# A change to a kernel

A Trainium2 kernel in raw Bass. Each change is traced through the code before it is run; then its result is given, and at the end why.

## The inputs

From the reference program:

~~~python
kernel_name = 'mk_decoder_preln_d1_seqx_r4_e2fa70'
~~~

The reference program's inputs, by name, type and shape:

~~~text
x: float32 [32, 128, 512]
ctx_512: float32 [32, 128, 128]
L0_attn_Wr: float32 [512, 512]
L0_attn_br: float32 [512]
L0_attn_Wk: float32 [512, 512]
L0_attn_bk: float32 [512]
L0_attn_Wv: float32 [512, 512]
L0_attn_bv: float32 [512]
L0_attn_Wg: float32 [512, 512]
L0_attn_bg: float32 [512]
L0_attn_Wo: float32 [512, 512]
L0_attn_bo: float32 [512]
L0_attn_ln_g: float32 [512]
L0_attn_ln_b: float32 [512]
L0_attn_maa_k: float32 [512]
L0_attn_maa_v: float32 [512]
L0_attn_maa_r: float32 [512]
L0_attn_maa_g: float32 [512]
L0_attn_time_decay: float32 [32]
L0_attn_time_faaaa: float32 [32]
L0_ffn_ln_w: float32 [512]
L0_ffn_ln_b: float32 [512]
L0_ffn_W1: float32 [2048, 512]
L0_ffn_b1: float32 [2048]
L0_ffn_W2: float32 [512, 2048]
L0_ffn_b2: float32 [512]
~~~

## The kernel

This version passes the check below. Parts that the changes do not touch are left out, as marked.

~~~python
from contextlib import ExitStack
import numpy as np
import concourse.bass as bass
from concourse import mybir
F32 = mybir.dt.float32
BF16 = mybir.dt.bfloat16
I16 = mybir.dt.int16
U16 = mybir.dt.uint16
I8 = mybir.dt.int8
ALU = mybir.AluOpType
ACT = mybir.ActivationFunctionType
AX_X = mybir.AxisListType.X
P = 128
NSEQ = 32
T = 128
C = 512
KT = C // P
H = 32
D = C // H
NKV = 8
GQ = H // NKV
# ... lines 22 to 27 stand in the diff
BLK = 32
EPS = 1e-5
# ... lines 30 to 35 left out
UNSCALE = 2.0 ** -10
TABLE_EXP = "natural_log_exp_and_others"
TABLE_GELU = "gelu_apprx_tanh_and_others"
R_WEIGHTS = ("Wv", "Wk", "Wr", "Wg", "Wo")
COLUMNS = ("bv", "bk", "br", "bg", "ln_g", "ln_b", "maa_v", "maa_k", "maa_r", "maa_g")
ROWS = ("bo", "ffn_ln_w", "ffn_ln_b", "b2")
def build(nc, x, ctx_in, weights, w12, columns, rows, heads, b1, masks_in, out):
    with ExitStack() as ctx:
        def sb(name, shape, dtype=F32):
            return ctx.enter_context(nc.sbuf_tensor(name, shape, dtype))
        named = {}
        def sem(name):
            if name not in named:
                named[name] = ctx.enter_context(nc.semaphore(name))
            return named[name]
        rt = ctx.enter_context(nc.psum_tensor("rt", [P, 4 * 512], F32))
        bank_a, bank_b, bank_o, bank_y = (ctx.enter_context(nc.psum_tensor(f"bank_{k}", [P, 512], F32)) for k in "aboy")
        def rtb(g):
            return rt[:, g * 512:(g + 1) * 512]
        wt = {k: sb(f"w_{k}", [P, KT, C]) for k in R_WEIGHTS}
        w1q = sb("w1q", [P, FT, KT, P], BF16)
        w2q = sb("w2q", [P, FT, C], BF16)
        masks = sb("masks", [P, 3 * P + 6 * HALF + 2])
        ident, headmean, centre = (masks[:, i * P:(i + 1) * P] for i in range(3))
        minus_dist, on_diagonal = (masks[:, 3 * P + i * 3 * HALF:3 * P + (i + 1) * 3 * HALF] for i in range(2))
        parity = masks[:, 3 * P + 6 * HALF:]
# ... lines 62 to 72 left out
        b1row = sb("b1row", [P, FF])
        xin = [sb(f"xin{i}", [P, C]) for i in range(3)]
# ... lines 75 to 78 left out
        shift = {k: sb(f"shift_{k}", [P, 2]) for k in "qxf"}
        xT = sb("xT", [P, KT, T + 1])
# ... lines 81 to 86 stand in the diff
        rT = sb("rT", [P, KT, T])
        rz = sb("rz", [P, KT, 4, HALF])
        att = sb("att", [P, 4, 2, 3, HALF])
        yT = sb("yT", [P, KT, T])
        gh = sb("gh", [P, KT, T])
        gt = sb("gt", [P, KT, T])
        x1 = [sb(f"x1_{i}", [P, C]) for i in range(2)]
        context = [sb(f"context{i}", [P, 3, 2 * P]) for i in range(2)]
        kv = [t[:, 0, :].rearrange("p (h c) -> p h c", c=2 * D) for t in context]
        kx, kd = ([t[:, k, :].rearrange("p (i t) -> p i t", i=2) for t in context] for k in (1, 2))
        xq = sb("xq", [P, GQ, NKV * D])
# ... lines 98 to 101 left out
        pT = sb("pT", [P, 4, GQ * T])
        oT = sb("oT", [P, GQ, T])
        odense = sb("odense", [P, GQ, T])
        oden = sb("oden", [P, T])
        rden = sb("rden", [P, H])
        x2 = [sb(f"x2_{i}", [P, C]) for i in range(3)]
        a_bf = [sb(f"a{i}", [P, C], BF16) for i in range(2)]
        hw = sb("hw", [P, C])
        hz = sb("hz", [P, 2 * C], BF16)
        h_bf = hz[:, 0:C]
        zo = sb("zo", [P, 2 * C], BF16)
        z_bf, o_bf = [hz[:, C:2 * C], zo[:, 0:C]], zo[:, C:2 * C]
        hqT = sb("hqT", [P, KT, T], BF16)
# ... lines 115 to 120 stand in the diff
        sizes = (("h", 16), ("g0", 32), ("g1", 32))
        amax = {k: sb(f"amax_{k}", [P, n]) for k, n in sizes}
        unit, pow2 = ({k: sb(f"{name}_{k}", [P, n, 2], BF16) for k, n in sizes} for name in ("unit", "pow2"))
        wv_rows = pT[:, :, :].rearrange("p g n -> p (g n)")
# ... lines 125 to 132 left out
        def in_pairs(ap):
            return ap.rearrange("p (b k two) -> p b k two", k=BLK // 2, two=2)
        def pair_per_block(ap, nb):
            return ap[:, :, :].unsqueeze(2).to_broadcast([P, nb, BLK // 2, 2])
        def heads4(ap):
            return ap.rearrange("p (h t) -> p h t", h=4)
# ... lines 139 to 150 left out
        def _(e):
# ... lines 152 to 155 left out
            def load(name):
                dst, src = once[name]
# ... lines 158 to 195 left out
                    e.wait_ge(sem("pe_dT"), n)
                e.dma_start(oden[D * i:D * i + D, :], src[D:P:32, :, :].rearrange("g j t -> g (j t)")).then_inc(sem(f"sp_oden{i}"), 16)
            def even_sums(n):
                e.wait_ge(sem("act_oT0"), n + 1)
                sums_gathered(n, 0, odense)
            def odd_outputs(n):
                e.wait_ge(sem("act_oT1"), n + 1)
                sums_gathered(n, 1, oT)
                e.wait_ge(sem("sp_oden0"), 16 * (n + 1))
                for g in range(4):
                    e.dma_start(odense[32 * g + D:32 * g + 32, :, :], oT[32 * g:32 * g + D, :, :]).then_inc(sem("sp_odense"), 16)
# ... lines 207 to 211 left out
            def w12_turned(n):
                e.wait_ge(sem("dve_w_q"), n + 1)
                k, half = n // 2 % 4, n % 2
                if n < 8:
                    dst = w1q[:, 4 * k + 2 * half:4 * k + 2 * half + 2, :, :].rearrange("p m k n -> p (m k) n")
                else:
                    dst = w2q[:, 8 * half:8 * half + 8, k * P:(k + 1) * P]
                e.dma_start(dst, wq[n % 2], transpose=True).then_inc(sem(f"sp_wT{n % 2}"), 16)
            def hidden_turned(n):
                e.wait_ge(sem("dve_hq"), n + 1)
                if n:
                    for j in range(4):
                        e.wait_ge(sem(f"pe_z{j}"), n)
                e.dma_start(hqT[:, :, :], h_bf, transpose=True).then_inc(sem("sp_hqT"), 16)
            def gelu_turned(n, i):
                e.wait_ge(sem(f"dve_gq{i}"), n + 1)
                if n:
                    e.wait_ge(sem(f"pe_down{i}"), n)
# ... lines 230 to 236 stand in the diff
                    e.wait_ge(sem(f"sp_out{i}"), 16 * len(range(i, NSEQ, 3)))
# ... lines 238 to 245 left out
            load("Wk")
# ... lines 247 to 613 left out
            hidden_turned(29)
            gelu_turned(28, 0)
            even_sums(30)
            gelu_turned(28, 1)
            odd_outputs(30)
            queries_spread(31)
            maxima_to_rows(31)
# ... lines 621 to 635 stand in the diff
        @block.tensor
        def _(e):
            def turn_x(n):
                e.wait_ge(sem("act_xn"), n + 1)
                for c in range(KT):
                    done = e.transpose(bank_o[:, c * P:(c + 1) * P], xn[:, c * P:(c + 1) * P], ident[:, :])
                done.then_inc(sem("pe_xT"), 1)
            def centre_values():
                e.wait_ge(sem("sp_Wv"), 16)
                e.wait_ge(sem("sp_masks"), 16)
                e.wait_ge(sem("sp_columns"), 16)
                for f in range(KT):
                    for c in range(KT):
                        at = f * C + c * P
# ... lines 650 to 670 left out
            def scores_r(n, i):
# ... lines 672 to 676 left out
                for mm in range(2):
                    m = 2 * i + mm
                    for side, keys, q0, q1 in pieces:
                        for g in range(4):
                            rows32 = slice(32 * g, 32 * g + 32)
                            at = (3 * mm + q0 % 3) * HALF
# ... lines 683 to 686 left out
            def values_r(n, i):
# ... lines 688 to 692 left out
                for mm in range(2):
# ... lines 694 to 697 left out
                    for a in range(2):
                        for g in range(4):
                            at = a * H * D + 2 * D * (4 * m + g)
# ... lines 701 to 706 left out
                    e.wait_ge(sem("sp_masks"), 16)
# ... lines 708 to 730 left out
            def turn_maxima(n):
                e.wait_ge(sem("dve_mx0"), n + 1)
                e.wait_ge(sem("dve_mx1"), n + 1)
                e.transpose(bank_o[:, 0:P], negm[:, :], ident[:, :]).then_inc(sem("pe_mT"), 1)
            def scores_x(n, i):
                e.wait_ge(sem("sp_neg"), 16 * (n + 1))
                for g in range(4):
                    rows32 = slice(32 * g, 32 * g + 32)
                    done = e.matmul(rtb(g), kx[n % 2][rows32, i, :], qx[rows32, i, :, :], start=True, stop=True)
# ... lines 740 to 747 stand in the diff
                for i in range(2):
                    e.wait_ge(sem(f"sp_oden{i}"), 16 * (n + 1))
                e.transpose(bank_o[:, 0:P], oden[:, :], ident[:, :]).then_inc(sem("pe_dT"), 1)
            def turn_out(n):
                e.wait_ge(sem("sp_odense"), 64 * (n + 1))
# ... lines 753 to 760 stand in the diff
                for c in range(KT):
                    done = e.matmul(bank[:, :], hqT[:, c, :], w1q[:, 4 * j:4 * j + 4, c, :],
# ... lines 763 to 773 stand in the diff
                e.wait_ge(sem("pool_zeros"), 1)
# ... lines 775 to 830 left out
            e.wait_ge(sem("act_oT0"), 1)
            values_x(0, 1)
            scores_r(2, 0)
            e.wait_ge(sem("act_oT1"), 1)
# ... lines 835 to 841 left out
            e.wait_ge(sem("dve_rd"), 1)
# ... lines 843 to 851 left out
            e.wait_ge(sem("dve_nm"), 1)
# ... lines 853 to 868 left out
            e.wait_ge(sem("act_oT0"), 2)
# ... lines 870 to 874 left out
            e.wait_ge(sem("act_oT1"), 2)
# ... lines 876 to 878 left out
            e.wait_ge(sem("dve_ze1"), 1)
            up(0, 3, bank_b)
            scores_max(2, 1)
            e.wait_ge(sem("dve_rd"), 2)
            turn_x(4)
            e.wait_ge(sem("dve_ze0"), 1)
# ... lines 885 to 891 left out
            e.wait_ge(sem("dve_ze3"), 1)
# ... lines 893 to 895 left out
            e.wait_ge(sem("dve_nm"), 2)
            turn_maxima(2)
            e.wait_ge(sem("dve_ze2"), 1)
# ... lines 899 to 918 left out
            e.wait_ge(sem("act_oT0"), 3)
# ... lines 920 to 926 left out
            e.wait_ge(sem("dve_ze1"), 2)
            up(1, 3, bank_b)
            e.wait_ge(sem("act_oT1"), 3)
            turn_sums(2)
            scores_max(3, 1)
            e.wait_ge(sem("dve_ze0"), 2)
# ... lines 933 to 935 left out
            e.wait_ge(sem("dve_rd"), 3)
# ... lines 937 to 941 left out
            e.wait_ge(sem("dve_ze3"), 2)
# ... lines 943 to 945 left out
            e.wait_ge(sem("dve_nm"), 3)
            turn_maxima(3)
            e.wait_ge(sem("dve_ze2"), 2)
# ... lines 949 to 963 left out
            e.wait_ge(sem("act_ex1"), 4)
            scores_r(5, 0)
            e.wait_ge(sem("act_oT0"), 4)
# ... lines 967 to 969 left out
            e.wait_ge(sem("act_oT1"), 4)
# ... lines 971 to 976 left out
            e.wait_ge(sem("dve_ze0"), 3)
# ... lines 978 to 980 left out
            e.wait_ge(sem("dve_ze1"), 3)
# ... lines 982 to 984 left out
            e.wait_ge(sem("dve_rd"), 4)
            turn_out(3)
            e.wait_ge(sem("dve_ze3"), 3)
# ... lines 988 to 990 left out
            e.wait_ge(sem("dve_ze2"), 3)
# ... lines 992 to 994 left out
            e.wait_ge(sem("dve_nm"), 4)
# ... lines 996 to 1013 left out
            e.wait_ge(sem("act_ex1"), 5)
            scores_r(6, 0)
            e.wait_ge(sem("act_oT0"), 5)
            values_x(4, 1)
            up(3, 1, bank_b)
            e.wait_ge(sem("act_oT1"), 5)
# ... lines 1020 to 1027 left out
            e.wait_ge(sem("dve_ze1"), 4)
# ... lines 1029 to 1032 left out
            e.wait_ge(sem("dve_ze0"), 4)
            up(3, 2, bank_a)
            e.wait_ge(sem("dve_rd"), 5)
            turn_out(4)
            e.wait_ge(sem("dve_ze3"), 4)
# ... lines 1038 to 1040 left out
            e.wait_ge(sem("dve_ze2"), 4)
# ... lines 1042 to 1044 left out
            e.wait_ge(sem("dve_nm"), 5)
# ... lines 1046 to 1067 left out
            e.wait_ge(sem("act_oT0"), 6)
            values_x(5, 1)
            scores_r(7, 0)
            e.wait_ge(sem("dve_ze1"), 5)
            up(4, 3, bank_b)
            e.wait_ge(sem("act_oT1"), 6)
# ... lines 1074 to 1078 left out
            e.wait_ge(sem("dve_ze0"), 5)
# ... lines 1080 to 1084 left out
            e.wait_ge(sem("dve_rd"), 6)
            turn_out(5)
            e.wait_ge(sem("dve_ze3"), 5)
# ... lines 1088 to 1090 left out
            e.wait_ge(sem("dve_ze2"), 5)
# ... lines 1092 to 1094 left out
            e.wait_ge(sem("dve_nm"), 6)
# ... lines 1096 to 1117 left out
            e.wait_ge(sem("act_oT0"), 7)
# ... lines 1119 to 1123 left out
            e.wait_ge(sem("dve_ze1"), 6)
# ... lines 1125 to 1127 left out
            e.wait_ge(sem("dve_ze0"), 6)
            up(5, 2, bank_a)
            e.wait_ge(sem("act_oT1"), 7)
            turn_x(9)
            scores_max(7, 1)
            e.wait_ge(sem("dve_ze3"), 6)
# ... lines 1134 to 1138 left out
            e.wait_ge(sem("dve_rd"), 7)
            turn_out(6)
            e.wait_ge(sem("dve_ze2"), 6)
# ... lines 1142 to 1144 left out
            e.wait_ge(sem("dve_nm"), 7)
# ... lines 1146 to 1167 left out
            e.wait_ge(sem("act_oT0"), 8)
            values_x(7, 1)
            scores_r(9, 0)
            e.wait_ge(sem("dve_ze0"), 7)
# ... lines 1172 to 1175 left out
            e.wait_ge(sem("act_oT1"), 8)
# ... lines 1177 to 1179 left out
            e.wait_ge(sem("dve_ze1"), 7)
            up(6, 3, bank_b)
            e.wait_ge(sem("dve_rd"), 8)
# ... lines 1183 to 1186 left out
            e.wait_ge(sem("dve_ze3"), 7)
# ... lines 1188 to 1190 left out
            e.wait_ge(sem("dve_ze2"), 7)
# ... lines 1192 to 1194 left out
            e.wait_ge(sem("dve_nm"), 8)
# ... lines 1196 to 1217 left out
            e.wait_ge(sem("act_ex1"), 9)
            scores_r(10, 0)
            e.wait_ge(sem("act_oT0"), 9)
# ... lines 1221 to 1224 left out
            e.wait_ge(sem("dve_ze0"), 8)
# ... lines 1226 to 1228 left out
            e.wait_ge(sem("act_oT1"), 9)
            turn_sums(8)
            e.wait_ge(sem("dve_ze1"), 8)
            up(7, 3, bank_b)
            e.wait_ge(sem("dve_rd"), 9)
# ... lines 1234 to 1237 left out
            e.wait_ge(sem("dve_ze3"), 8)
# ... lines 1239 to 1241 left out
            e.wait_ge(sem("dve_ze2"), 8)
# ... lines 1243 to 1245 left out
            e.wait_ge(sem("dve_nm"), 9)
# ... lines 1247 to 1267 left out
            e.wait_ge(sem("dve_ze1"), 9)
            up(8, 3, bank_b)
            e.wait_ge(sem("act_oT0"), 10)
# ... lines 1271 to 1275 left out
            e.wait_ge(sem("act_oT1"), 10)
# ... lines 1277 to 1279 left out
            e.wait_ge(sem("dve_ze0"), 9)
            up(8, 2, bank_a)
            e.wait_ge(sem("dve_rd"), 10)
# ... lines 1283 to 1286 left out
            e.wait_ge(sem("dve_ze3"), 9)
# ... lines 1288 to 1290 left out
            e.wait_ge(sem("dve_ze2"), 9)
# ... lines 1292 to 1294 left out
            e.wait_ge(sem("dve_nm"), 10)
# ... lines 1296 to 1316 left out
            e.wait_ge(sem("act_oT0"), 11)
            values_x(10, 1)
            scores_r(12, 0)
            e.wait_ge(sem("dve_ze1"), 10)
# ... lines 1321 to 1323 left out
            e.wait_ge(sem("dve_ze0"), 10)
            up(9, 2, bank_a)
            e.wait_ge(sem("act_oT1"), 11)
# ... lines 1327 to 1329 left out
            e.wait_ge(sem("dve_rd"), 11)
# ... lines 1331 to 1335 left out
            e.wait_ge(sem("dve_ze3"), 10)
# ... lines 1337 to 1339 left out
            e.wait_ge(sem("dve_ze2"), 10)
# ... lines 1341 to 1343 left out
            e.wait_ge(sem("dve_nm"), 11)
# ... lines 1345 to 1365 left out
            e.wait_ge(sem("act_oT0"), 12)
# ... lines 1367 to 1370 left out
            e.wait_ge(sem("dve_ze1"), 11)
# ... lines 1372 to 1374 left out
                e.wait_ge(sem("act_oT1"), n - 2)
# ... lines 1376 to 1378 left out
                e.wait_ge(sem("dve_ze0"), n - 3)
                up(n - 4, 2, bank_a)
                e.wait_ge(sem("dve_rd"), n - 2)
# ... lines 1382 to 1385 left out
                e.wait_ge(sem("dve_ze3"), n - 3)
# ... lines 1387 to 1389 left out
                e.wait_ge(sem("dve_ze2"), n - 3)
# ... lines 1391 to 1393 left out
                e.wait_ge(sem("dve_nm"), n - 2)
# ... lines 1395 to 1415 left out
                e.wait_ge(sem("act_oT0"), n - 1)
                values_x(n - 2, 1)
                scores_r(n, 0)
                e.wait_ge(sem("dve_ze1"), n - 2)
# ... lines 1420 to 1422 left out
            e.wait_ge(sem("act_oT1"), 24)
# ... lines 1424 to 1429 left out
            e.wait_ge(sem("dve_ze0"), 23)
            up(22, 2, bank_a)
            scores_max(24, 1)
            e.wait_ge(sem("dve_rd"), 24)
            turn_out(23)
            e.wait_ge(sem("dve_ze3"), 23)
# ... lines 1436 to 1438 left out
            e.wait_ge(sem("dve_ze2"), 23)
# ... lines 1440 to 1442 left out
            e.wait_ge(sem("dve_nm"), 24)
# ... lines 1444 to 1464 left out
            e.wait_ge(sem("act_ex1"), 25)
            scores_r(26, 0)
            e.wait_ge(sem("act_oT0"), 25)
            values_x(24, 1)
            e.wait_ge(sem("dve_ze1"), 24)
# ... lines 1470 to 1475 left out
            e.wait_ge(sem("dve_ze0"), 24)
            up(23, 2, bank_a)
            e.wait_ge(sem("act_oT1"), 25)
            turn_sums(24)
            scores_max(25, 1)
            e.wait_ge(sem("dve_rd"), 25)
            turn_x(27)
            e.wait_ge(sem("dve_ze3"), 24)
# ... lines 1484 to 1492 left out
            e.wait_ge(sem("dve_nm"), 25)
            turn_maxima(25)
            e.wait_ge(sem("dve_ze2"), 24)
# ... lines 1496 to 1509 left out
            e.wait_ge(sem("act_oT0"), 26)
# ... lines 1511 to 1519 left out
            e.wait_ge(sem("act_oT1"), 26)
            turn_sums(25)
            scores_max(26, 1)
            e.wait_ge(sem("dve_ze1"), 25)
            up(24, 3, bank_b)
            e.wait_ge(sem("dve_ze0"), 25)
# ... lines 1526 to 1531 left out
            e.wait_ge(sem("dve_rd"), 26)
            turn_x(28)
            e.wait_ge(sem("dve_ze3"), 25)
# ... lines 1535 to 1539 left out
            e.wait_ge(sem("dve_nm"), 26)
# ... lines 1541 to 1764 left out
            e.wait_ge(sem("dve_ze1"), 30)
            up(29, 3, bank_b)
            e.wait_ge(sem("dve_rd"), 31)
            turn_maxima(31)
            e.wait_ge(sem("act_neg"), 32)
            turn_out(30)
            scores_x(31, 0)
            e.wait_ge(sem("dve_nm"), 31)
# ... lines 1773 to 1776 left out
            e.wait_ge(sem("act_oT0"), 32)
            values_x(31, 1)
# ... lines 1779 to 1807 stand in the diff
            def norm_stats(name, src):
                e.bn_stats(stats[name][:, :], src).then_inc(sem(f"dve_mv_{name}"), 1)
            def norm_mv(name, n):
# ... lines 1811 to 1815 left out
                if name != "g":
                    e.wait_ge(sem(f"dve_mv_{name}"), 3 * n + 2)
                    e.tensor_scalar(shift[name][:, 0:1], mv[name][:, 0:1], -1.0, None,
                                    ALU.mult).then_inc(sem(f"dve_mv_{name}"), 1)
# ... lines 1820 to 1822 left out
            def stats_x(n):
# ... lines 1824 to 1830 stand in the diff
                norm_stats("g", a_bf[n % 2][:, :])
# ... lines 1832 to 1834 left out
            def mixed(n, name):
# ... lines 1836 to 1838 left out
                for c in range(KT):
                    done = e.scalar_tensor_tensor(mix[name][:, c, :], xx[:, c, :], col[f"maa_{name}"][:, c:c + 1],
                                                  xT[:, c, 1:T + 1], ALU.mult, ALU.add)
# ... lines 1842 to 1871 left out
            def gated_y(n):
                e.wait_ge(sem("dve_yz"), n + 1)
                e.tensor_tensor(yT[:, :, :], yT[:, :, :], gh[:, :, :], ALU.add).then_inc(sem("dve_yT"), 1)
            def first_sum(n):
                e.wait_ge(sem("pe_out"), n + 1)
                e.wait_ge(sem("pool_xb"), n + 1)
                if n >= 2:
                    e.wait_ge(sem("pool_x2"), n - 1)
                e.tensor_tensor(x1[n % 2][:, :], bank_y[:, :], xin[n % 3][:, :], ALU.add).then_inc(sem("dve_x1"), 1)
            def maxima(n, i):
# ... lines 1882 to 1884 left out
                e.tensor_reduce(negm[:, 0:H].rearrange("p (g a j) -> p g j a", g=4, a=2)[:, :, 2 * i:2 * i + 2, :],
                                rt[:, :].rearrange("p (g j a s) -> p g j a s", g=4, j=2, a=2), AX_X, ALU.max,
                                negate=True).then_inc(sem(f"dve_mx{i}"), 1)
            def denominators(n):
# ... lines 1889 to 1905 stand in the diff
                    e.wait_ge(sem("sp_rows"), 16 * 4)
                    e.wait_ge(sem("sp_wT1"), turned(15))
                e.scalar_tensor_tensor(hw[:, :], a_bf[n % 2][:, :], mv["g"][:, 0:1], row["ffn_ln_w"][:, :],
                                       ALU.subtract, ALU.mult).then_inc(sem("dve_hchain"), 1)
            def hidden(n):
                e.wait_ge(sem("dve_hchain"), 5 * n + 1)
                e.wait_ge(sem("act_rs_g"), 2 * n + 2)
                if n:
                    e.wait_ge(sem("sp_hqT"), 16 * n)
                else:
                    e.wait_ge(sem("sp_wT0"), turned(14))
                e.scalar_tensor_tensor(h_bf, hw[:, :], rstd["g"][:, 0:1], row["ffn_ln_b"][:, :],
                                       ALU.mult, ALU.add).then_inc(sem("dve_hchain"), 1)
            def block_max(key, src, after, n, name):
                e.wait_ge(sem(after), n)
                e.tensor_reduce(amax[key][:, :], blocks(src), AX_X, ALU.max,
                                apply_absolute_value=True).then_inc(sem(name), 1)
# ... lines 1923 to 1932 left out
            def hidden_max(n):
                block_max("h", h_bf, "dve_hchain", 5 * n + 2, "dve_hchain")
# ... lines 1935 to 1937 left out
            def hidden_scale(n):
                e.wait_ge(sem("dve_hchain"), 5 * n + 5)
                e.tensor_tensor(in_pairs(h_bf.bitcast(I16)), in_pairs(h_bf), pair_per_block(unit["h"], 16),
                                ALU.mult).then_inc(sem("dve_hint"), 1)
            def hidden_quantised(n):
                e.wait_ge(sem("dve_hint"), n + 1)
                e.scalar_tensor_tensor(blocks(h_bf), blocks(h_bf.bitcast(I16)), MOST, per_block(pow2["h"], 16),
# ... lines 1945 to 1973 stand in the diff
                    e.wait_ge(sem("dve_res"), n)
                    e.wait_ge(sem("pool_y"), n)
                e.scalar_tensor_tensor(o_bf, bank_y[:, :], UNSCALE, row["b2"][:, :], ALU.mult,
                                       ALU.add).then_inc(sem("dve_o"), 1)
            def residual(n):
                e.wait_ge(sem("dve_o"), n + 1)
# ... lines 1980 to 1985 stand in the diff
                e.tensor_reduce(amax[key][:, :], blocks(wst[n % 2]), AX_X, ALU.max,
# ... lines 1987 to 1989 left out
            def w12_quantise(n):
# ... lines 1991 to 1993 left out
                e.tensor_tensor(in_pairs(wq[n % 2]), in_pairs(w_int[n % 2]), pair_per_block(pow2[f"g{n % 2}"], 32),
                                ALU.mult).then_inc(sem("dve_w_q"), 1)
            def distances(i):
                e.wait_ge(sem("dve_rate"), 1)
                e.wait_ge(sem("sp_masks"), 16)
                e.tensor_tensor(squares_of(wm[:, i, :, :, :, :]), by_kind(minus_dist), by_head(rate, i), ALU.mult).then_inc(sem(f"dve_distance{i}"), 1)
            def bonus_added(i):
                e.wait_ge(sem(f"act_wm{i}"), 1)
                e.wait_ge(sem("pool_diagonal"), i + 1)
                half = wm[:, i, :, :, :, :].rearrange("p g m k t -> p (g m k t)")
# ... lines 2004 to 3385 left out
            second_out(29)
            residual(29)
            up_out(30, 0, bank_a)
            denominators(31)
# ... lines 3390 to 3395 stand in the diff
            up_out(30, 3, bank_b)
# ... lines 3397 to 3405 left out
            gelu_max(30, 1)
# ... lines 3407 to 3430 stand in the diff
                per = 2 if name == "g" else 3
                e.wait_ge(sem(f"dve_mv_{name}"), per * n + 2)
# ... lines 3433 to 3436 left out
            def rstd_exp(name, n):
                per = 2 if name == "g" else 3
                e.wait_ge(sem(f"act_rs_{name}"), per * n + 1)
                e.activation(rstd[name][:, :], logv[name][:, :], ACT.Exp, scale=-0.5).then_inc(sem(f"act_rs_{name}"), 1)
# ... lines 3441 to 3513 left out
            def head_rstd(n):
                e.wait_ge(sem("act_expv"), 2 * n + 1)
                e.activation(yT[:, :, :], yT[:, :, :], ACT.Exp, scale=-0.5).then_inc(sem("act_expv"), 1)
            def queries_x(n):
# ... lines 3518 to 3522 left out
                e.activation(qdense[:, :, :], heads4(rtb(0)), ACT.Copy).then_inc(sem("act_qdense"), 1)
            def maxima_turned(n):
                e.wait_ge(sem("pe_mT"), n + 1)
                if n:
                    e.wait_ge(sem("sp_neg"), 16 * n)
# ... lines 3528 to 3538 stand in the diff
                if n:
                    e.wait_ge(sem("pe_ot"), n)
                    e.wait_ge(sem("sp_oden0"), 16 * n)
                    e.wait_ge(sem("sp_odense"), 64 * n)
                e.activation(odense[:, :, :], heads4(bank_o[:, :]), ACT.Copy).then_inc(sem("act_oT0"), 1)
            def out_odd(n):
# ... lines 3545 to 3548 left out
                e.activation(oT[:, :, :], heads4(bank_o[:, :]), ACT.Copy).then_inc(sem("act_oT1"), 1)
            def values_copied(n):
# ... lines 3551 to 3554 left out
                e.activation(vp[0:HALF, :, :], vz[0:HALF, 0:H * D].rearrange("p (q c) -> p q c", q=PAIRS),
# ... lines 3556 to 3566 stand in the diff
                e.activation(half, half, ACT.Exp).then_inc(sem(f"act_wm{i}"), 1)
            def w12_rounded(n):
# ... lines 3569 to 3573 left out
                e.activation(w_int[n % 2].bitcast(I8)[:, 1::2], wst[n % 2], ACT.Copy).then_inc(sem("act_w_int"), 1)
            def centred():
                e.wait_ge(sem("pe_centred"), 1)
                e.activation(wt["Wv"][:, :, :].rearrange("p k n -> p (k n)"), rt[:, :], ACT.Copy).then_inc(sem("act_Wv"), 1)
                e.activation(bv_row[:, :], bank_y[:, :], ACT.Copy).then_inc(sem("act_Wv"), 1)
            def rate_exp():
                e.wait_ge(sem("sp_heads"), 16)
                e.activation(rate[:, :], rate[:, :], ACT.Exp).then_inc(sem("act_rate"), 1)
# ... lines 3582 to 4739 left out
            rstd_log("g", 31)
            rstd_exp("g", 31)
# ... lines 4742 to 4751 stand in the diff
                e.wait_ge(sem("dve_xx"), n + 1)
                if n:
                    e.wait_ge(sem(f"pe_{name}"), n)
                for c in range(KT):
                    done = e.tensor_scalar(mix[name][:, c, :], xx[:, c, :], col[f"maa_{name}"][:, c:c + 1], 1.0,
                                           ALU.mult, ALU.mult)
                done.then_inc(sem(f"pool_part{name}"), 1)
                e.wait_ge(sem(f"pool_part{name}"), n + 1)
                e.tensor_tensor(mix[name][:, :, :], mix[name][:, :, :], xT[:, :, 1:T + 1],
                                ALU.add).then_inc(sem(f"pool_mix{name}"), 1)
            def by_parity(n):
# ... lines 4763 to 4766 left out
                else:
                    e.wait_ge(sem("sp_masks"), 16)
# ... lines 4769 to 4771 left out
                e.tensor_scalar(rz[:, :, 3, :], rT[:, :, 0:HALF], parity[:, 1:2], 1.0, ALU.mult,
                                ALU.mult).then_inc(sem("pool_rz"), 1)
            def with_bias(n):
# ... lines 4775 to 4778 left out
                e.tensor_tensor(xin[n % 3][:, :], xin[n % 3][:, :], row["bo"][:, :], ALU.add).then_inc(sem("pool_xb"), 1)
            def gate_parts(n):
                e.wait_ge(sem("dve_gate"), n + 1)
                e.tensor_tensor(gh[:, :, :], gt[:, :, :], per_col(half_ln[:, 1, :]), ALU.mult).then_inc(sem("pool_G2"), 1)
                e.wait_ge(sem("pool_G2"), n + 1)
                e.tensor_tensor(gt[:, :, :], gt[:, :, :], per_col(half_ln[:, 0, :]), ALU.mult).then_inc(sem("pool_G1"), 1)
            def gate_rstd(n):
                e.wait_ge(sem("act_expv"), 2 * n + 2)
                e.wait_ge(sem("pool_G1"), n + 1)
                e.tensor_tensor(gt[:, :, :], gt[:, :, :], yT[:, :, :], ALU.mult).then_inc(sem("pool_rsG"), 1)
            def second_sum(n):
# ... lines 4790 to 4796 stand in the diff
            def last_sum(n):
                e.wait_ge(sem("dve_res"), n + 1)
                e.tensor_tensor(x2[n % 3][:, :], x2[n % 3][:, :], o_bf, ALU.add).then_inc(sem("pool_y"), 1)
            def w12_scaled(n):
                w = blocks(wst[n % 2])
                e.wait_ge(sem("dve_w_pow2"), n + 1)
                e.tensor_tensor(w, w, per_block(unit[f"g{n % 2}"], 32), ALU.mult).then_inc(sem("pool_w_scale"), 1)
# ... lines 4804 to 4807 left out
            def bonuses(i):
                if i:
                    e.wait_ge(sem("dve_wm"), 1)
                else:
# ... lines 4812 to 4817 stand in the diff
                e.memset(qx[:, :, :, :], 0.0)
                e.memset(negm[:, H:], 0.0)
                e.memset(oden[:, :], 0.0)
                e.memset(eps[:, :], EPS)
                e.memset(eps_head[:, :], EPS_HEAD).then_inc(sem("pool_zeros"), 1)
# ... lines 4823 to 4828 stand in the diff
            w12_scaled(1)
# ... lines 4830 to 5145 left out
            last_sum(26)
            last_sum(27)
            second_sum(29)
# ... lines 5149 to 5152 left out
            gelu_scale(29, 0)
            last_sum(28)
# ... lines 5155 to 5167 stand in the diff
    distance = np.where(s < t, s + 1 - t, -NEVER)
    kinds = [np.concatenate([distance[:HALF, :HALF]] * 2)] + [distance[:, HALF:]] * 2
    diagonals = [np.concatenate([np.eye(HALF)] * 2)] + [np.eye(P)[:, HALF:]] * 2
    return np.concatenate([
        np.eye(P),
        (head[:, None] == head[None, :]) / D,
        np.eye(P) - (head[:, None] == head[None, :]) / D,
# ... lines 5175 to 5214 left out
~~~

## The check

Each version is built for the chip and then run in the instruction-level simulator with its race detector on. The run must end, and the outputs must be finite and agree with the reference within bounds. A version can fail by a data race, a semaphore race, a deadlock, NaN or inf, wrong values, a read of memory that it has not written, or a refusal by the build. The simulator fills memory that was never written with NaN and refuses most reads of bytes that still belong to an earlier tile. The race detector takes semaphore waits and drains, with what follows from them, as order. Queue order serves between TensorE's matmuls and transposes, except in the row-tile case below; on another engine it does not order a compute instruction's write after an earlier compute instruction's read, whatever the distance. It also counts as data races, when nothing orders them, two engines on one PSUM bank and 32-partition quadrant, reads included; two matmuls from different row tiles of one tiling mode into one bank and quadrant; and two Pool instructions in which different Q7 cores both read or both write the same 16 partitions, the cores being counted from each operand's start partition. A wait on an engine's compute instruction covers its earlier compute instructions. Most reads of SBUF or PSUM bytes last written under another tensor's name are refused, padding included.

## Change 1, to the kernel above

~~~diff
--- before.py
+++ after.py
@@ -22,6 +22,7 @@
 FF = 4 * C
 FT = FF // P
 HALF = T // 2
+LAST = NSEQ - 1
 PAIRS = H // 2
 ODD = H * D + D
 PIECES = 16
@@ -81,6 +82,8 @@
         xx = sb("xx", [P, KT, T])
         xn = xx[:, :, :].rearrange("p k t -> p (k t)")
         mix = {k: sb(f"mix_{k}", [P, KT, T]) for k in "vkrg"}
+        place = sb("place", [P, D + P])
+        ident_bf = sb("ident_bf", [P, P], BF16)
         vz = sb("vz", [P, ODD + H * D + D])
         vp = sb("vp", [P, PAIRS, 2 * D])
         kT = sb("kT", [P, KT, T])
@@ -115,6 +118,15 @@
         gmem = sb("gmem", [P, FF])
         g_bf = gmem[:, 0:FF // 2].bitcast(BF16)
         gqT = gmem[:, FF // 2:FF].bitcast(BF16).rearrange("p (t n) -> p t n", t=FT)
+        last_g, last_gT = (wt["Wk"][:, 2 * i:2 * i + 2, :].bitcast(BF16) for i in range(2))
+        last_g = last_g.rearrange("p k n -> p (k n)")
+        last_gT = last_gT.rearrange("p k (t n) -> p (k t) n", n=P)
+        last_z = wt["Wg"][:, 0:2, :].bitcast(BF16).rearrange("p k n -> p (k n)")
+        last_pT = wt["Wr"]
+        def z_of(n, j):
+            return last_z[:, j * C:(j + 1) * C] if n == LAST else z_bf[j % 2]
+        def g_half(n, i):
+            return (last_g if n == LAST else g_bf)[:, 2 * C * i:2 * C * (i + 1)]
         wst = [gmem[:, i * (FF // 2):(i + 1) * (FF // 2)] for i in range(2)]
         w_int = [t[:, :].bitcast(I16) for t in (x2[2], zo)]
         wq = [hz[:, :], hw[:, :].bitcast(BF16)]
@@ -230,7 +242,10 @@
                 e.dma_start(gqT[:, 8 * i:8 * i + 8, :], g_bf[:, 2 * C * i:2 * C * (i + 1)],
                             transpose=True).then_inc(sem(f"sp_gqT{i}"), 16)
             def store(n):
-                e.wait_ge(sem("pool_y"), n + 1)
+                if n == LAST:
+                    e.wait_ge(sem("dve_res"), n + 2)
+                else:
+                    e.wait_ge(sem("pool_y"), n + 1)
                 e.dma_start(out[n], x2[n % 3][:, :]).then_inc(sem(f"sp_out{n % 3}"), 16)
             def outputs_landed():
                 for i in range(3):
@@ -621,15 +636,10 @@
             gelu_turned(29, 0)
             gelu_turned(29, 1)
             store(28)
-            even_sums(31)
             hidden_turned(30)
-            odd_outputs(31)
             store(29)
-            hidden_turned(31)
             gelu_turned(30, 0)
             gelu_turned(30, 1)
-            gelu_turned(31, 0)
-            gelu_turned(31, 1)
             store(30)
             store(31)
             outputs_landed()
@@ -740,8 +750,9 @@
                 done.then_inc(sem(f"pe_Xt{i}"), 1)
             def values_x(n, i):
                 e.wait_ge(sem(f"act_ex{i}"), n + 1)
+                src = last_pT if (n, i) == (LAST, 1) else pT
                 for g in range(4):
-                    done = e.matmul(bank_o[32 * g:32 * g + 32, :], kv[n % 2][:, 2 * g + i, :], pT[:, g, :],
+                    done = e.matmul(bank_o[32 * g:32 * g + 32, :], kv[n % 2][:, 2 * g + i, :], src[:, g, :],
                                     start=True, stop=True)
                 done.then_inc(sem(f"pe_Xo{i}"), 1)
             def turn_sums(n):
@@ -753,8 +764,41 @@
                 for j in range(GQ):
                     done = e.transpose(bank_o[:, j * P:(j + 1) * P], odense[:, j, :], ident[:, :])
                 done.then_inc(sem("pe_ot"), 1)
+            def last_even(n):
+                e.wait_ge(sem("act_oT0"), n + 1)
+                e.wait_ge(sem("pool_place"), 1)
+                for j in range(GQ):
+                    e.matmul(rtb(j)[:, 0:P], odense[:, j, :], place[:, D:D + P], start=True, stop=False)
+            def last_odd(n):
+                e.wait_ge(sem("act_oT1"), n + 1)
+                for i, src in enumerate((odense, oT)):
+                    for j in range(GQ):
+                        at = 4 * (GQ * i + j)
+                        done = e.matmul(bank_o[:, at:at + 4], src[:, j, :], ident[:, D:P:32], start=True, stop=True)
+                done.then_inc(sem("pe_dT"), 1)
+                for j in range(GQ):
+                    done = e.matmul(rtb(j)[:, 0:P], oT[:, j, :], place[:, 0:P], start=False, stop=True)
+                done.then_inc(sem("pe_ot"), 1)
+            def turn_hidden(n):
+                e.wait_ge(sem("dve_hq"), n + 1)
+                e.wait_ge(sem("pool_place"), 1)
+                for c in range(KT):
+                    done = e.matmul(bank_a[:, c * T:(c + 1) * T], h_bf[:, c * P:(c + 1) * P], ident_bf[:, :],
+                                    start=True, stop=True)
+                done.then_inc(sem("pe_turned"), 1)
+            def turn_gelu(n, i):
+                e.wait_ge(sem(f"dve_gq{i}"), n + 1)
+                for k, bank in enumerate((bank_a, bank_b)):
+                    for c in range(KT):
+                        at = 2 * C * i + C * k + P * c
+                        done = e.matmul(bank[:, c * T:(c + 1) * T], last_g[:, at:at + P], ident_bf[:, :],
+                                        start=True, stop=True)
+                done.then_inc(sem("pe_turned"), 1)
             def up(n, j, bank):
-                e.wait_ge(sem("sp_hqT"), 16 * (n + 1))
+                if n == LAST:
+                    e.wait_ge(sem("act_turned"), 1)
+                else:
+                    e.wait_ge(sem("sp_hqT"), 16 * (n + 1))
                 if n == 0:
                     for k in (2 * j, 2 * j + 1):
                         e.wait_ge(sem(f"sp_wT{k % 2}"), turned(k))
@@ -763,11 +807,16 @@
                                     start=(c == 0), stop=(c == KT - 1))
                 done.then_inc(sem(f"pe_z{j}"), 1)
             def down(n, i):
-                e.wait_ge(sem(f"sp_gqT{i}"), 16 * (n + 1))
+                if n == LAST:
+                    e.wait_ge(sem("act_turned"), i + 2)
+                    e.wait_ge(sem("dve_turned"), i + 1)
+                else:
+                    e.wait_ge(sem(f"sp_gqT{i}"), 16 * (n + 1))
+                turned_g = last_gT if n == LAST else gqT
                 if n == 0:
                     e.wait_ge(sem(f"sp_wT{i}"), turned(14 + i))
                 for t in range(8 * i, 8 * i + 8):
-                    done = e.matmul(bank_y[:, :], gqT[:, t, :], w2q[:, t, :], start=(t == 0), stop=(t == FT - 1))
+                    done = e.matmul(bank_y[:, :], turned_g[:, t, :], w2q[:, t, :], start=(t == 0), stop=(t == FT - 1))
                 done.then_inc(sem(f"pe_down{i}"), 1)
             def start_pe():
                 e.wait_ge(sem("sp_masks"), 16)
@@ -1779,29 +1828,34 @@
             down(29, 1)
             e.wait_ge(sem("dve_ze2"), 30)
             up(30, 0, bank_a)
-            e.wait_ge(sem("act_oT1"), 32)
-            turn_sums(31)
             e.wait_ge(sem("dve_ze3"), 30)
             up(30, 1, bank_b)
-            e.wait_ge(sem("dve_rd"), 32)
-            turn_out(31)
             e.wait_ge(sem("dve_ze0"), 31)
             up(30, 2, bank_a)
             e.wait_ge(sem("dve_ze1"), 31)
             up(30, 3, bank_b)
-            e.wait_ge(sem("dve_ze3"), 31)
-            up(31, 1, bank_b)
-            e.wait_ge(sem("dve_ze2"), 31)
-            up(31, 0, bank_a)
-            e.wait_ge(sem("dve_ze1"), 32)
-            up(31, 3, bank_b)
-            e.wait_ge(sem("dve_ze0"), 32)
-            up(31, 2, bank_a)
             e.wait_ge(sem("dve_o"), 30)
             down(30, 0)
             down(30, 1)
+            e.wait_ge(sem("act_ex1"), 32)
+            last_even(31)
+            last_odd(31)
+            e.wait_ge(sem("dve_ze0"), 31)
+            e.wait_ge(sem("dve_ze2"), 31)
+            turn_hidden(31)
+            e.wait_ge(sem("dve_nm"), 32)
+            up(31, 0, rtb(0))
+            up(31, 1, rtb(1))
+            up(31, 2, rtb(2))
+            up(31, 3, rtb(3))
+            e.wait_ge(sem("act_turned"), 1)
+            e.wait_ge(sem("dve_ze3"), 31)
+            turn_gelu(31, 0)
             e.wait_ge(sem("dve_o"), 31)
             down(31, 0)
+            e.wait_ge(sem("act_turned"), 2)
+            e.wait_ge(sem("dve_turned"), 1)
+            turn_gelu(31, 1)
             down(31, 1)
         @block.vector
         def _(e):
@@ -1824,7 +1878,10 @@
                 e.wait_ge(sem("dve_x1"), n + 1)
                 norm_stats("x", x1[n % 2][:, :])
             def stats_f(n):
-                e.wait_ge(sem("pool_x2"), n + 1)
+                if n == LAST:
+                    e.wait_ge(sem("dve_nm"), n + 2)
+                else:
+                    e.wait_ge(sem("pool_x2"), n + 1)
                 norm_stats("f", x2[n % 3][:, :])
             def stats_g(n):
                 e.wait_ge(sem("act_a"), n + 1)
@@ -1889,17 +1946,28 @@
                 e.wait_ge(sem("pe_dT"), n + 1)
                 if n:
                     e.wait_ge(sem("dve_nm"), n)
+                if n == LAST:
+                    sums = bank_o[:, 0:H].rearrange("p (i j g) -> p i g j", i=2, j=GQ)
+                else:
+                    sums = bank_o[:, 0:H].rearrange("p (i g j) -> p i g j", g=4, i=2)
                 e.reciprocal(rden[:, :].rearrange("p (g i j) -> p i g j", g=4, i=2),
-                             bank_o[:, 0:H].rearrange("p (i g j) -> p i g j", g=4, i=2)).then_inc(sem("dve_rd"), 1)
+                             sums).then_inc(sem("dve_rd"), 1)
             def normalise_o(n):
                 e.wait_ge(sem("dve_rd"), n + 1)
                 e.wait_ge(sem("pe_ot"), n + 1)
                 if n >= 3:
                     e.wait_ge(sem(f"sp_out{n % 3}"), 16 * (n // 3))
+                if n == LAST:
+                    outputs = rt[:, :].rearrange("p (j c) -> p j c", j=GQ)[:, :, 0:P].rearrange("p j (h d) -> p h j d", d=D)
+                else:
+                    outputs = bank_o[:, :].rearrange("p (j h d) -> p h j d", j=GQ, d=D)
                 e.tensor_tensor(x2[n % 3][:, :].rearrange("p (h j d) -> p h j d", h=NKV, d=D),
-                                bank_o[:, :].rearrange("p (j h d) -> p h j d", j=GQ, d=D),
+                                outputs,
                                 rden[:, :].rearrange("p (h j) -> p h j", j=GQ).unsqueeze(3).to_broadcast([P, NKV, GQ, D]),
                                 ALU.mult).then_inc(sem("dve_nm"), 1)
+            def second_sum(n):
+                e.wait_ge(sem("dve_nm"), n + 1)
+                e.tensor_tensor(x2[n % 3][:, :], x2[n % 3][:, :], x1[n % 2][:, :], ALU.add).then_inc(sem("dve_nm"), 1)
             def weighted(n):
                 e.wait_ge(sem("dve_mv_g"), 2 * n + 2)
                 if n == 0:
@@ -1945,29 +2013,43 @@
                                        ALU.min, ALU.mult).then_inc(sem("dve_hq"), 1)
             def up_out(n, j, bank):
                 e.wait_ge(sem(f"pe_z{j}"), n + 1)
-                if j >= 2:
+                if n == LAST:
+                    pass
+                elif j >= 2:
                     e.wait_ge(sem(f"act_ge{j - 2}"), n + 1)
                 elif n:
                     e.wait_ge(sem(f"act_ge{j + 2}"), n)
                 else:
                     e.wait_ge(sem("sp_b1"), 16)
-                e.scalar_tensor_tensor(z_bf[j % 2], bank[:, :], UNSCALE, b1row[:, j * C:(j + 1) * C], ALU.mult,
+                e.scalar_tensor_tensor(z_of(n, j), bank[:, :], UNSCALE, b1row[:, j * C:(j + 1) * C], ALU.mult,
                                        ALU.add).then_inc(sem(f"dve_ze{j}"), 1)
             def gelu_max(n, i):
                 e.wait_ge(sem(f"act_ge{2 * i}"), n + 1)
-                block_max(f"g{i}", g_bf[:, 2 * C * i:2 * C * (i + 1)], f"act_ge{2 * i + 1}", n + 1, f"dve_gchain{i}")
+                block_max(f"g{i}", g_half(n, i), f"act_ge{2 * i + 1}", n + 1, f"dve_gchain{i}")
             def gelu_pow2(n, i):
                 block_floor(f"g{i}", f"dve_gchain{i}", 4 * n + 1)
                 block_pow2(f"g{i}", 32, f"dve_gchain{i}", 4 * n + 2).then_inc(sem(f"dve_gchain{i}"), 1)
+            def gelu_scale(n, i):
+                half = g_half(n, i)
+                e.wait_ge(sem(f"dve_gchain{i}"), 4 * n + 3)
+                e.tensor_tensor(in_pairs(half), in_pairs(half), pair_per_block(unit[f"g{i}"], 32),
+                                ALU.mult).then_inc(sem("dve_gchain1"), 1)
             def gelu_round(n, i):
-                half = g_bf[:, 2 * C * i:2 * C * (i + 1)]
-                e.wait_ge(sem(f"pool_gsc{i}"), n + 1)
+                half = g_half(n, i)
+                if n == LAST and i == 1:
+                    e.wait_ge(sem("dve_gchain1"), 4 * n + 4)
+                else:
+                    e.wait_ge(sem(f"pool_gsc{i}"), n + 1)
                 e.tensor_scalar(half.bitcast(I16), half, MOST, None, ALU.min).then_inc(sem(f"dve_gchain{i}"), 1)
             def gelu_quantised(n, i):
-                half = g_bf[:, 2 * C * i:2 * C * (i + 1)]
-                e.wait_ge(sem(f"dve_gchain{i}"), 4 * n + 4)
+                half = g_half(n, i)
+                e.wait_ge(sem(f"dve_gchain{i}"), 4 * n + (5 if (n, i) == (LAST, 1) else 4))
                 e.tensor_tensor(in_pairs(half), in_pairs(half.bitcast(I16)), pair_per_block(pow2[f"g{i}"], 32),
                                 ALU.mult).then_inc(sem(f"dve_gq{i}"), 1)
+            def gelu_copied(n, i):
+                e.wait_ge(sem("pe_turned"), i + 2)
+                e.tensor_scalar(last_gT[:, 8 * i + 4:8 * i + 8, :], heads4(bank_b[:, :]), 1.0, None,
+                                ALU.mult).then_inc(sem("dve_turned"), 1)
             def second_out(n):
                 e.wait_ge(sem("pe_down1"), n + 1)
                 if n:
@@ -1980,6 +2062,9 @@
                 if n:
                     e.wait_ge(sem("pool_y"), n)
                 e.tensor_tensor(o_bf, a_bf[n % 2][:, :], o_bf, ALU.add).then_inc(sem("dve_res"), 1)
+            def last_sum(n):
+                e.wait_ge(sem("dve_res"), n + 1)
+                e.tensor_tensor(x2[n % 3][:, :], x2[n % 3][:, :], o_bf, ALU.add).then_inc(sem("dve_res"), 1)
             def w12_scale(n):
                 key = f"g{n % 2}"
                 e.wait_ge(sem(f"sp_w{n % 2}"), 16 * (n // 2 + 1))
@@ -3390,6 +3475,7 @@
             up_out(30, 1, bank_b)
             normalise_o(31)
             gelu_max(30, 0)
+            second_sum(31)
             stats_f(31)
             norm_mv("f", 31)
             gelu_pow2(30, 0)
@@ -3407,24 +3493,28 @@
             gelu_round(30, 0)
             gelu_quantised(30, 0)
             gelu_pow2(30, 1)
-            up_out(31, 1, bank_b)
             gelu_round(30, 1)
             gelu_quantised(30, 1)
-            up_out(31, 0, bank_a)
-            up_out(31, 3, bank_b)
+            up_out(31, 0, rtb(0))
+            up_out(31, 1, rtb(1))
             gelu_max(31, 0)
             gelu_pow2(31, 0)
-            up_out(31, 2, bank_a)
+            up_out(31, 2, rtb(2))
+            up_out(31, 3, rtb(3))
+            second_out(30)
+            residual(30)
+            gelu_round(31, 0)
+            gelu_quantised(31, 0)
+            gelu_copied(31, 0)
             gelu_max(31, 1)
-            gelu_round(31, 0)
             gelu_pow2(31, 1)
-            gelu_quantised(31, 0)
-            second_out(30)
+            gelu_scale(31, 1)
             gelu_round(31, 1)
             gelu_quantised(31, 1)
-            residual(30)
+            gelu_copied(31, 1)
             second_out(31)
             residual(31)
+            last_sum(31)
         @block.scalar
         def _(e):
             def rstd_log(name, n):
@@ -3528,11 +3618,14 @@
                 e.activation(negT[:, :], bank_o[0:H, 0:T], ACT.Copy).then_inc(sem("act_neg"), 1)
             def weights_x(n, i):
                 e.wait_ge(sem(f"pe_Xt{i}"), n + 1)
-                if i == 1:
+                dst = last_pT if (n, i) == (LAST, 1) else pT
+                if (n, i) == (LAST, 1):
+                    pass
+                elif i == 1:
                     e.wait_ge(sem("pe_Xo0"), n + 1)
                 elif n:
                     e.wait_ge(sem("pe_Xo1"), n)
-                e.activation(pT[:, :, :].rearrange("p g n -> p (g n)"), rt[:, :], ACT.Exp,
+                e.activation(dst[:, :, :].rearrange("p g n -> p (g n)"), rt[:, :], ACT.Exp,
                              scale=float(D) ** -0.5).then_inc(sem(f"act_ex{i}"), 1)
             def out_even(n):
                 e.wait_ge(sem("pe_Xo0"), n + 1)
@@ -3556,11 +3649,21 @@
                              ACT.Copy).then_inc(sem("act_vp"), 1)
             def gelu(n, j):
                 e.wait_ge(sem(f"dve_ze{j}"), n + 1)
-                if n:
+                if n == LAST:
+                    pass
+                elif n:
                     e.wait_ge(sem(f"sp_gqT{j // 2}"), 16 * n)
                 else:
                     e.wait_ge(sem("dve_w_q"), PIECES)
-                e.activation(g_bf[:, j * C:(j + 1) * C], z_bf[j % 2], ACT.Gelu_apprx_tanh).then_inc(sem(f"act_ge{j}"), 1)
+                e.activation(g_half(n, j // 2)[:, j % 2 * C:(j % 2 + 1) * C], z_of(n, j), ACT.Gelu_apprx_tanh).then_inc(sem(f"act_ge{j}"), 1)
+            def hidden_copied(n):
+                e.wait_ge(sem("pe_turned"), 1)
+                for j in range(4):
+                    e.wait_ge(sem(f"pe_z{j}"), n)
+                e.activation(hqT[:, :, :], heads4(bank_a[:, :]), ACT.Copy).then_inc(sem("act_turned"), 1)
+            def gelu_copied(n, i):
+                e.wait_ge(sem("pe_turned"), i + 2)
+                e.activation(last_gT[:, 8 * i:8 * i + 4, :], heads4(bank_a[:, :]), ACT.Copy).then_inc(sem("act_turned"), 1)
             def decays(i):
                 half = wm[:, i, :, :, :, :].rearrange("p g m k t -> p (g m k t)")
                 e.wait_ge(sem(f"dve_distance{i}"), 1)
@@ -4742,10 +4845,13 @@
             e.preload_act_table_set(TABLE_GELU)
             gelu(30, 3)
             gelu(30, 2)
+            hidden_copied(31)
+            gelu(31, 0)
             gelu(31, 1)
-            gelu(31, 0)
+            gelu(31, 2)
             gelu(31, 3)
-            gelu(31, 2)
+            gelu_copied(31, 0)
+            gelu_copied(31, 1)
         @block.gpsimd
         def _(e):
             def mixed(n, name):
@@ -4790,7 +4896,7 @@
                 e.wait_ge(sem("dve_nm"), n + 1)
                 e.tensor_tensor(x2[n % 3][:, :], x2[n % 3][:, :], x1[n % 2][:, :], ALU.add).then_inc(sem("pool_x2"), 1)
             def gelu_scale(n, i):
-                half = g_bf[:, 2 * C * i:2 * C * (i + 1)]
+                half = g_half(n, i)
                 e.wait_ge(sem(f"dve_gchain{i}"), 4 * n + 3)
                 e.tensor_tensor(blocks(half), blocks(half), per_block(unit[f"g{i}"], 32),
                                 ALU.mult).then_inc(sem(f"pool_gsc{i}"), 1)
@@ -4812,6 +4918,12 @@
                     e.wait_ge(sem("sp_masks"), 16)
                     e.wait_ge(sem("sp_heads"), 16)
                 e.tensor_tensor(squares_of(att[:, :, :, :, :]), by_kind(on_diagonal), by_head(bonus, i), ALU.mult).then_inc(sem("pool_diagonal"), 1)
+            def placing():
+                e.wait_ge(sem("sp_masks"), 16)
+                e.memset(place[:, 0:D], 0.0)
+                e.tensor_scalar(ident_bf[:, :], ident[:, :], 1.0, 1.0, ALU.mult, ALU.mult)
+                e.tensor_scalar(place[:, D:D + P], ident[:, :], parity[:, 0:1], 1.0, ALU.mult,
+                                ALU.mult).then_inc(sem("pool_place"), 1)
             def zeros():
                 e.memset(vz[:, :], 0.0)
                 e.memset(xT[:, :, 0:1], 0.0)
@@ -4823,6 +4935,7 @@
                 e.wait_ge(sem("sp_columns"), 16)
                 e.wait_ge(sem("dve_columns"), 1)
             zeros()
+            placing()
             bonuses(0)
             low_bytes()
             w12_scaled(0)
@@ -5155,13 +5268,10 @@
             second_sum(30)
             gelu_scale(29, 1)
             last_sum(29)
-            second_sum(31)
             gelu_scale(30, 0)
             gelu_scale(30, 1)
             gelu_scale(31, 0)
-            gelu_scale(31, 1)
             last_sum(30)
-            last_sum(31)
 def constants():
     s, t = np.arange(P)[:, None], np.arange(T)[None, :]
     head = np.arange(P) // D
~~~

### Trace

1. The diff, hunk by hunk.
- `LAST = 31`.
- New tensors `place` [128, 144] fp32 and `ident_bf` [128, 128] bf16.
- Views: `last_g` = Wk[0:2], `last_gT` = Wk[2:4], `last_z` = Wg[0:2], `last_pT` = Wr; helpers `z_of` and `g_half`.
- SP: `store(31)` waits `dve_res`; `even_sums(31)`, `odd_outputs(31)`, `hidden_turned(31)`, `gelu_turned(31, *)` are gone.
- PE: `values_x` takes its source by n and i. New `last_even`, `last_odd`, `turn_hidden`, `turn_gelu`. `up` and `down` wait on `act_turned` and `dve_turned` for 31.
- PE tail: `turn_sums(31)` and `turn_out(31)` are removed, and `last_even(31)`, `last_odd(31)` come after `down(30, 1)`.
- DVE: `stats_f`, `denominators`, `normalise_o`, `second_sum`, `up_out`, gelu functions and `last_sum` altered or added; tail reordered.
- ACT: `weights_x`, `gelu`, `hidden_copied`, `gelu_copied`. Pool: `placing`; its sums for 31 and `gelu_scale(31, 1)` removed.

2. Views. Wk[:, 0:2, :] is 1024 fp32 = 2048 bf16 = 4C, as `last_g` needs. `last_gT` becomes 16 × 128, disjoint from it. `last_z` holds 4 × 512. Wr is [128, 4, 512], the shape of `pT`. Growth is 576 + 256 = 832 bytes per partition. The total cannot be formed, since lines 62-72 and others are left out.

3. Can ACT overwrite Wr while PE reads it? `weights_x(31, 1)` waits `pe_Xt1` ≥ 32. The scores of block 31 depend on its earlier projections, and the Trainium skill's TensorE page says that matmuls complete in program order. That wait covers the reads of Wr.

4. `place`: columns D.. are `ident` times parity 0, so `last_even` yields out[t, c] = odense[c, j, t] on the selected rows. `place[:, 0:P]` is the same shifted by 16, with columns 0-15 zeroed, so output column c takes oT row c-16. `pool_place` is incremented on the last of Pool's three writes, and a wait on it covers the earlier ones. The parity constants are left out.

5. Denominator columns. `last_odd` writes `at = 4 * (4i + j)`, running 0..28 in steps of 4, each with four columns g from `ident[:, D:P:32]`. That is (i j g), and `denominators(31)` reads `"p (i j g) -> p i g j"`. The layouts agree. Each of these matmuls is a group by itself, so clearing bits by `start=True` loses no data.

6. Accumulation in rt. `last_even` opens `rtb(j)[:, 0:P]`, and `last_odd` adds with `start=False` in the same bank. The matmuls between them go to `bank_o`. ACT's read of rt is closed by `e.wait_ge(sem("act_ex1"), 32)`.

7. The PE and DVE tails, run by hand. Who raises `pe_dT` to 32? `turn_sums(0..30)` gives 31 increments. The 32nd was in `turn_sums(31)`, placed before `up(30, 1, bank_b)`. Now it is only in `last_odd(31)`: `done.then_inc(sem("pe_dT"), 1)`.
PE order now: `up(30, 0)`, wait `dve_ze3` ≥ 30, `up(30, 1)`, wait `dve_ze0` ≥ 31, `up(30, 2)`, wait `dve_ze1` ≥ 31, `up(30, 3)`, wait `dve_o` ≥ 30, `down(30, 0)`, `down(30, 1)`, wait `act_ex1` ≥ 32, `last_even(31)`, `last_odd(31)`.

8. DVE order: `second_out(29)`, `residual(29)`, `up_out(30, 0, bank_a)`, `denominators(31)`, `up_out(30, 1, bank_b)`, `normalise_o(31)`. By line numbers, `denominators(31)` is old line 3389 and `up_out(30, 1, bank_b)` is old line 3390, the first line of the hunk at 3390. Nothing stands between them, and the diff moves neither.
`denominators(31)` begins with `e.wait_ge(sem("pe_dT"), n + 1)`, a wait for 32. The diff keeps that line.

9. Does `dve_ze1` reach 31 some other way? `up_out(n, j, bank)` increments `dve_ze{j}` once per n, and `up(29, 3)` waits `dve_ze1` ≥ 30, the one from `up_out(29, 1)`. So 31 needs `up_out(30, 1)`, which DVE issues only after its wait in `denominators(31)` passes. PE stands at `dve_ze1` ≥ 31 with `pe_dT` = 31, while DVE stands at `pe_dT` ≥ 32 with `dve_ze1` = 30. Neither can move, whatever the timing.

10. Is there a second tie? `down(30, 0)` waits `sp_gqT0` ≥ 496, raised by `gelu_turned(30, 0)`, which waits `dve_gq0` ≥ 31. That comes from `gelu_quantised(30, 0)`, listed on DVE after both `denominators(31)` and `normalise_o(31)`. So the two `down(30, *)` calls ahead of `last_odd(31)` form the same cycle again.

11. Remaining places, briefly. `dve_gchain1` for 31: max 125, floor 126, pow2 127, scale 128, round 129. `gelu_round` waits 4·31 + 4 = 128 and `gelu_quantised` waits 129, so the counts agree. `dve_nm`: `normalise_o(31)` gives 32, `second_sum(31)` gives 33, and `stats_f` waits 33. `dve_res`: residual 32, `last_sum` 33, and `store` waits 33. `pe_turned` runs 1, 2, 3 against waits 1, 2, 3.

12. Bank reuse after the stuck point. `turn_hidden` writes `bank_a` after `dve_ze0` and `dve_ze2` ≥ 31; `up(31, *)` writes rt after `dve_nm` ≥ 32; `turn_gelu(31, 0)` waits `act_turned` ≥ 1 and `dve_ze3` ≥ 31. These are guarded, but they are never reached.

13. Weighing: no printed line shows a race or a bad operand met earlier. The cycle of steps 7 to 9 holds on every schedule. The forecast is that the run stops near block 31 with PE and DVE waiting on each other, and SP, ACT and Pool queued behind them.

Verdict before the run: it deadlocks (chance of passing: 2 in 100).

### Result

The version deadlocked.

~~~text
DeadlockException: Deadlock detected!
simulate(): machine quiescent with 9 timeline(s) still parked — deadlock:
  Core 0: DVE waits for PE, PE waits for DVE.
  Core 0: DVE is stuck at I-15280 (EventSemaphore, just before kernel.py:1953): pe_dT (Sem142) is 31 and must be >= 32. PE I-10807 (Matmult, kernel.py:777) would add 1, but comes 34 instructions after I-10768, where PE is stuck.
  Core 0: PE is stuck at I-10768 (EventSemaphore, just before kernel.py:806): dve_ze1 (Sem199) is 30 and must be >= 31. DVE I-15284 (TensorScalarPtr, kernel.py:2024) would add 1, but comes 3 instructions after I-15280, where DVE is stuck; 1 more instruction would add to it.
  Core 0: ACT is stuck at I-19324 (EventSemaphore, just before kernel.py:3658): dve_ze1 (Sem199) is 30 and must be >= 31. DVE I-15284 (TensorScalarPtr, kernel.py:2024) would add 1, but comes 3 instructions after I-15280, where DVE is stuck; 1 more instruction would add to it.
  Core 0: SP is stuck at I-1541 (EventSemaphore, just before kernel.py:242): dve_gq0 (Sem145) is 30 and must be >= 31. DVE I-15340 (TensorTensor, kernel.py:2047) would add 1, but comes 35 instructions after I-15280, where DVE is stuck; 1 more instruction would add to it.
  Core 0: PL is stuck at I-20686 (TensorTensor, kernel.py:4901): dve_gchain0 (Sem236) is 120 and must be >= 123. DVE I-15291 (TensorReduce, ker
~~~

## Trying a fix

Steps 7 to 9 found it: DVE waits at `pe_dT` 31 of 32, PE at `dve_ze1` 30 of 31. ACT and SP follow; Pool's line is cut. `last_odd(31)` must precede both `up(30, 2, bank_a)` and, by step 10, `down(30, 0)`; the slot of `turn_sums(31)` serves both.

~~~diff
--- before.py
+++ after.py
@@ -1829,4 +1829,7 @@
             e.wait_ge(sem("dve_ze2"), 30)
             up(30, 0, bank_a)
+            e.wait_ge(sem("act_ex1"), 32)
+            last_even(31)
+            last_odd(31)
             e.wait_ge(sem("dve_ze3"), 30)
             up(30, 1, bank_b)
@@ -1838,7 +1841,4 @@
             down(30, 0)
             down(30, 1)
-            e.wait_ge(sem("act_ex1"), 32)
-            last_even(31)
-            last_odd(31)
             e.wait_ge(sem("dve_ze0"), 31)
             e.wait_ge(sem("dve_ze2"), 31)
~~~

`last_odd(31)` now needs only `act_oT0`, `act_oT1`, `act_ex1` and `pool_place`, so `pe_dT` reaches 32 before PE needs `dve_ze1` 31. The banks `rt` and `bank_o` are free by the same waits. `normalise_o(31)` finds `pe_ot` at 32. The printed counts of the tail agree to the end. The risk is in what the deadlock hid: the left-out ACT function behind `act_a`, which may wait for `pool_x2`, the parity constants, and races in the reused weight tensors. Chance of passing: 77 in 100.

The patched version passed the check.

The run confirms that the earlier place of `last_even(31)` and `last_odd(31)` cures the deadlock; the patched version was not run on a chip. The cause's bound is too early: `up(30, 2, bank_a)` waits for `dve_ze0`, raised before `denominators(31)`. The bound is `e.wait_ge(sem("dve_ze1"), 31)`, ahead of `up(30, 3, bank_b)`. The patch gives up only the late place. `e.wait_ge(sem("act_ex1"), 32)` repeats the wait in `values_x(31, 1)`.

## Why change 1 failed

The deciding rule is in the code: each engine's stream stops at its wait, and the two waits need each other. The original kernel was protected by `turn_sums(31)` before `up(30, 1, bank_b)` and `turn_out(31)` right after it. A chip would hang too, since the Trainium skill's page on debugging hangs lists unsatisfiable semaphore waits as a cause; not run there.

The trace in hindsight. The forecast was right. Step 9 decided it, resting on the count in step 7 and the DVE order in step 8. Step 10's further tie through `down(30, 0)` is real in the code, and the patched version does not have it. Step 3 rested on left-out projection lines, and step 4 on the left-out parity constants. The failing run does not reach the accesses of step 12; the patched version's pass settles them for the checker only, along with the doubts of steps 3 and 4.

To carry over. When a producer is moved later on one engine's queue, list every wait it now stands behind, and check that none needs, directly or through other engines, an increment that the consumer's engine issues after its own wait for that producer.
